# A change to a kernel

A Trainium2 kernel in raw Bass. Each change is traced through the code before it is run; then its result is given, and at the end why.

## The inputs

From the reference program:

~~~python
kernel_name = 'mk_adj_resnorm_d2_adj_512_52d435'
~~~

The reference program's inputs, by name, type and shape:

~~~text
x: float32 [128, 128, 512]
adj: int32 [128, 128, 128]
L0_gnn_W1: float32 [512, 1024]
L0_gnn_att_src1: float32 [4, 256]
L0_gnn_att_dst1: float32 [4, 256]
L0_gnn_b1: float32 [1024]
L0_gnn_W2: float32 [1024, 512]
L0_gnn_att_src2: float32 [1, 512]
L0_gnn_att_dst2: float32 [1, 512]
L0_gnn_b2: float32 [512]
L1_gnn_W: float32 [512, 512]
L1_gnn_a: float32 [1024, 1]
~~~

## The kernel

This version passes the check below. Parts that the changes do not touch are left out, as marked.

~~~python
from contextlib import ExitStack
import concourse.bass as bass
from concourse import mybir
F32 = mybir.dt.float32
F32R = mybir.dt.float32r
BF16 = mybir.dt.bfloat16
I32 = mybir.dt.int32
ALU = mybir.AluOpType
ACT = mybir.ActivationFunctionType
AX = mybir.AxisListType
P = 128
MASKED = -9e15
SLOPE = 0.2
EPS = 1e-5
def resnorm_gat_kernel(nc, x, x_t, adj_t, w1, a_src1, a_dst1, b1, w2, a_src2, a_dst2, b2, w3, a3, out):
    B, N, D = x.shape
    H, F = a_src1.shape
    HF = H * F
    assert N == P and D % P == 0 and F == 256 and D == 512
    KT1, KT2, KT3 = D // P, HF // P, D // P
    C1 = HF + 2 * H
    C1P = C1 // 3
# ... lines 23 to 26 left out
    LOOP_FROM, LOOP_TO, STEPS = 6, B - 4, B + 4
    with ExitStack() as ctx:
        def sb(name, shape, dt=F32):
            return ctx.enter_context(nc.sbuf_tensor(name, shape, dt))
        def sem(name):
            return ctx.enter_context(nc.semaphore(name))
# ... lines 33 to 35 left out
        w1_hi, w1_lo = sb("w1_hi", [P, KT1, C1], F32R), sb("w1_lo", [P, KT1, C1], F32R)
# ... lines 37 to 46 left out
        mask0, mask1 = sb("mask0", [P, 2, N], BF16), sb("mask1", [P, 2, N], BF16)
        mask_t = sb("mask_t", [P, N], BF16)
        att1, att2, att3 = sb("att1", [P, 2 * H]), sb("att2", [P, 2]), sb("att3", [P, 2])
        xl = sb("xl", [P, C1])
        xl_hi, xl_lo = sb("xl_hi", [P, HF], F32R), sb("xl_lo", [P, HF], F32R)
        z1, e1, p1 = sb("z1", [P, H * N]), sb("e1", [P, H * N]), sb("p1", [P, H, N])
        p1_split = sb("p1_split", [P, H, 2, N], F32R)
        nmax1 = sb("nmax1", [P, H])
# ... lines 55 to 58 left out
        ht_hi, ht_lo = sb("ht_hi", [P, HF], F32R), sb("ht_lo", [P, HF], F32R)
# ... lines 60 to 65 left out
        y2, x1 = sb("y2", [P, D]), sb("x1", [P, 2, D])
# ... lines 67 to 69 left out
        z3, e3, p3 = sb("z3", [P, N]), sb("e3", [P, N]), sb("p3", [P, N])
        p3_hi, p3_lo = sb("p3_hi", [P, N], F32R), sb("p3_lo", [P, N], F32R)
        nmax3 = sb("nmax3", [P, 1])
        den3, rden3 = sb("den3", [P, 1]), sb("rden3", [P, 1])
        relu3, x1_relu3, y3 = sb("relu3", [P, D]), sb("x1_relu3", [P, D]), sb("y3", [P, D])
        res = sb("res", [P, 2, D])
        ln2, ln3 = sb("ln2", [P, 16]), sb("ln3", [P, 16])
        wide = ctx.enter_context(nc.psum_tensor("wide", [P, 3, 512], F32))
        pair = ctx.enter_context(nc.psum_tensor("pair", [P, 2, 512], F32))
        heads = ctx.enter_context(nc.psum_tensor("heads", [P, 2, 512], F32))
        score = ctx.enter_context(nc.psum_tensor("score", [P, 512], F32))
# ... lines 81 to 89 left out
        (xt_hi_s, xt_lo_s, x_b2_s, mask_t_s, mask0_s, mask1_s) = map(
            sem, ("xt_hi_s", "xt_lo_s", "x_b2_s", "mask_t_s", "mask0_s", "mask1_s"))
        (xw1_s, bcast1_s, pt1_s, av1_s) = map(sem, ("xw1_s", "bcast1_s", "pt1_s", "av1_s"))
        (hw2_s, bcast2_s, pt2_s, av2_s, x1t_s) = map(sem, ("hw2_s", "bcast2_s", "pt2_s", "av2_s", "x1t_s"))
        (xw3_s, bcast3_s, av3_s) = map(sem, ("xw3_s", "bcast3_s", "av3_s"))
        (att1_s, xl_s, xl_hi_s, xl_lo_s) = map(sem, ("att1_s", "xl_s", "xl_hi_s", "xl_lo_s"))
        (nmax1_s, z1_s, e1_s, p1_s, rden1_s, p1_hi_s, p1_lo_s) = map(
            sem, ("nmax1_s", "z1_s", "e1_s", "p1_s", "rden1_s", "p1_hi_s", "p1_lo_s"))
        (p1_n_s, o_hi_s, o1_s, ex_s, h_s, ht_hi_s, ht_lo_s) = map(sem, ("p1_n_s", "o_hi_s", "o1_s", "ex_s", "h_s", "ht_hi_s", "ht_lo_s"))
        x2_s, wh_s = sem("x2_s"), sem("wh_s")
        (att2_s, x2_hi_s, x2_lo_s, nmax2_s, z2_s, e2_s, p2_s, rden2_s, p2_hi_s, p2_lo_s) = map(
            sem, ("att2_s", "x2_hi_s", "x2_lo_s", "nmax2_s", "z2_s", "e2_s", "p2_s",
                  "rden2_s", "p2_hi_s", "p2_lo_s"))
        (y2_s, bn2_s, mv2_s, ve2_s, lnv2_s, guess2_s, step2_s, factor2_s, rstd2_s, x1_s, x1_hi_s, x1_lo_s) = map(
            sem, ("y2_s", "bn2_s", "mv2_s", "ve2_s", "lnv2_s", "guess2_s", "step2_s", "factor2_s", "rstd2_s",
                  "x1_s", "x1_hi_s", "x1_lo_s"))
        (att3_s, wh_hi_s, wh_lo_s, nmax3_s, z3_s, e3_s, p3_s, rden3_s, p3_hi_s, p3_lo_s) = map(
            sem, ("att3_s", "wh_hi_s", "wh_lo_s", "nmax3_s", "z3_s", "e3_s", "p3_s",
                  "rden3_s", "p3_hi_s", "p3_lo_s"))
        (relu3_s, x1_relu3_s, y3_s, bn3_s, mv3_s, ve3_s, lnv3_s, guess3_s, step3_s, factor3_s, rstd3_s, res_s) = map(
            sem, ("relu3_s", "x1_relu3_s", "y3_s", "bn3_s", "mv3_s", "ve3_s", "lnv3_s", "guess3_s", "step3_s",
                  "factor3_s", "rstd3_s", "res_s"))
        def live(g):
            return not isinstance(g, int) or 0 <= g < B
        def is_step(i, n):
            return isinstance(i, int) and i == n
        def wait(eng, s, g, per=1, short=0):
            if not isinstance(g, int) or g >= 0:
                eng.wait_ge(s, g * per + (per - short))
        def wait_dma(eng, s, g, c):
            if not isinstance(g, int) or g >= 0:
                eng.wait_ge(s[c], 8 * g + (16 - 8 * c))
        def run(eng, step):
            for i in range(LOOP_FROM):
                step(i, i % 2)
            with eng.Fori(LOOP_FROM, LOOP_TO, 2) as i:
                step(i, 0)
                step(i + 1, 1)
            for i in range(LOOP_TO, STEPS):
                step(i, i % 2)
# ... lines 130 to 139 left out
        for w, src, kts, per in ((W1, w1, KT1, 1), (W2, w2, KT2, 2), (W3, w3, KT3, 2)):
# ... lines 141 to 146 left out
        def products_through(u):
            return parts[u][6] + parts[u][2] * len(parts[u][0][5])
        def wait_weight(eng, us):
            eng.wait_ge(w_hi_made, us[-1] + 1)
            eng.wait_ge(w_lo_made, us[-1] + 1)
            eng.wait_ge(wa_hi_made, parts[us[0]][0][0])
            eng.wait_ge(wa_lo_made, parts[us[0]][0][0])
        block = ctx.enter_context(nc.Block())
        @block.sync
        def _(sp):
            def rows(v, n):
                return v.unsqueeze(0).broadcast_to([P, n])
            def load_part(u):
                _w, kt, n, src, raw, before, _ = parts[u]
                if before >= 0:
                    sp.wait_ge(w_hi_made, before + 1)
                    sp.wait_ge(w_lo_made, before + 1)
                    sp.wait_ge(product_made, products_through(before))
                sp.dma_start(raw, src[kt * P:(kt + n) * P, :].rearrange("(t p) n -> p t n", p=P)).then_inc(raw_in[u], 16)
            def load_xt(g, c):
                if live(g):
                    wait(sp, xt_hi_s, g - 2)
                    wait(sp, xt_lo_s, g - 2)
                    sp.dma_start(xt[:, c, :], x_t[g]).then_inc(xt_in[c], 16)
            def load_x(g, c):
                if live(g):
                    wait(sp, x_b2_s, g - 2)
                    sp.dma_start(x_in[:, c, :], x[g]).then_inc(x_in_s[c], 16)
            def load_adj(g, c):
                if live(g):
                    wait(sp, mask_t_s, g - 2)
                    wait(sp, mask1_s, g - 2)
                    sp.dma_start(adj[:, c, :], adj_t[g]).then_inc(adj_in[c], 16)
            def step(i, c):
                load_x(i, c)
                load_xt(i + 2, c)
                load_adj(i + 1, 1 - c)
                if is_step(i, 0):
                    load_part(PARTS3[1])
                g = i - 4
                if live(g):
                    wait(sp, res_s, g)
                    sp.dma_start(out[g], res[:, c, :]).then_inc(res_out[c], 16)
            load_xt(0, 0)
            load_part(0)
            sp.dma_start(a1_rows[0][:, :], rows(a_src1.rearrange("h f -> (h f)"), HF)).then_inc(vectors1_in, 16)
            sp.dma_start(a1_rows[1][:, :], rows(a_dst1.rearrange("h f -> (h f)"), HF)).then_inc(vectors1_in, 16)
            for u in PARTS1[1:]:
                load_part(u)
            sp.dma_start(a2_rows[:, 0, :], rows(a_src2.rearrange("h f -> (h f)"), D)).then_inc(vectors2_in, 16)
            sp.dma_start(a2_rows[:, 1, :], rows(a_dst2.rearrange("h f -> (h f)"), D)).then_inc(vectors2_in, 16)
            sp.dma_start(b1_rows[:, 0:HF], rows(b1, HF)).then_inc(bias_in, 16)
            sp.dma_start(b2_rows[:, :], rows(b2, D)).then_inc(bias_in, 16)
            load_adj(0, 0)
            load_xt(1, 1)
            sp.dma_start(a3_rows[:, :, :].rearrange("p a b -> p (a b)"),
                         rows(a3.rearrange("f o -> (f o)"), 2 * D)).then_inc(vectors3_in, 16)
            for u in (*PARTS2, PARTS3[0]):
                load_part(u)
            run(sp, step)
            for c in range(2):
                sp.wait_ge(res_out[c], 16 * (B // 2))
        @block.tensor
        def _(pe):
            pe.wait_ge(consts_made, 1)
            def split_matmul(dst, k, kts, lhs, rhs, last=None):
                n = 0
                for a, b in ((0, 0), (0, 1), (1, 0)):
                    for ch, d in enumerate(dst):
                        mm = pe.matmul(d, lhs[a], rhs[b](ch), start=(k == 0 and n == 0),
                                       stop=(k == kts - 1 and n == 2), skip_group_check=True)
                    n += 1
                return mm
            def xw1(g, c, kts):
                if not live(g):
                    return
                if kts[0] == 0:
                    if isinstance(g, int) and g == 0:
                        wait_weight(pe, PARTS1)
                    wait(pe, xt_hi_s, g)
                    wait(pe, xt_lo_s, g)
                    wait(pe, wh_s, g - 3)
                    wait(pe, p2_lo_s, g - 2)
                for k in kts:
                    mm = split_matmul(
                        [wide[:, ch, 0:C1P] for ch in range(3)], k, KT1,
                        (xt_hi[:, c, k * P:(k + 1) * P], xt_lo[:, c, k * P:(k + 1) * P]),
                        (lambda ch: w1_hi[:, k, ch * C1P:(ch + 1) * C1P],
                         lambda ch: w1_lo[:, k, ch * C1P:(ch + 1) * C1P]))
                if kts[-1] == KT1 - 1:
                    mm.then_inc(xw1_s, 1)
            def hw2(g, kts):
                if not live(g):
                    return
                if kts[0] == 0:
                    if isinstance(g, int) and g == 0:
                        wait_weight(pe, PARTS2)
                    wait(pe, y2_s, g - 1)
                    wait(pe, z3_s, g - 2)
                for k in kts:
                    if k in (0, KT2 // 2):
                        half = 1 if k == 0 else 0
                        wait(pe, ht_hi_s, g, 2, half)
                        wait(pe, ht_lo_s, g, 2, half)
                    mm = split_matmul(
                        [pair[:, ch, 0:C2P] for ch in range(2)], k, KT2,
                        (ht_hi[:, k * P:(k + 1) * P], ht_lo[:, k * P:(k + 1) * P]),
                        (lambda ch: w2_hi[:, k, ch * C2P:(ch + 1) * C2P],
                         lambda ch: w2_lo[:, k, ch * C2P:(ch + 1) * C2P]))
                if kts[-1] == KT2 - 1:
                    mm.then_inc(hw2_s, 1)
            def xw3(g, kts):
                if not live(g):
                    return
                if kts[0] == 0:
                    if isinstance(g, int) and g == 0:
                        wait_weight(pe, PARTS3)
                    wait(pe, x1_hi_s, g)
                    wait(pe, x1_lo_s, g)
                    if not isinstance(g, int) or g + 2 < B:
                        wait(pe, xl_s, g + 2)
                for k in kts:
                    mm = split_matmul(
                        [wide[:, ch, 0:C2P] for ch in range(2)], k, KT3,
                        (x1_hi[:, k * P:(k + 1) * P], x1_lo[:, k * P:(k + 1) * P]),
                        (lambda ch: w3_hi[:, k, ch * C2P:(ch + 1) * C2P],
                         lambda ch: w3_lo[:, k, ch * C2P:(ch + 1) * C2P]))
                if kts[-1] == KT3 - 1:
                    mm.then_inc(xw3_s, 1)
            def spread(dst, col, n, done):
                for k in range(n):
                    mm = pe.matmul(dst[:, k * N:(k + 1) * N], col[:, k:k + 1].broadcast_to([P, P]), ident[:, :],
                                   is_transpose=True, start=(k == 0), stop=(k == n - 1), skip_group_check=True)
                mm.then_inc(done, 1)
            def bcast1(g):
                if live(g):
                    wait(pe, att1_s, g)
                    wait(pe, p1_lo_s, g - 1)
                    spread(score, att1, H, bcast1_s)
            def bcast2(g):
                if live(g):
                    wait(pe, att2_s, g)
                    wait(pe, x1_lo_s, g - 1)
                    spread(wide[:, 2, :], att2, 1, bcast2_s)
            def bcast3(g):
                if live(g):
                    wait(pe, att3_s, g)
                    spread(pair[:, 1, :], att3, 1, bcast3_s)
            def pt1(g):
                if live(g):
                    wait(pe, p1_n_s, g)
                    for k in range(H):
                        mm = pe.transpose(score[:, k * N:(k + 1) * N], p1_n[:, k, :], ident[:, :])
                    mm.then_inc(pt1_s, 1)
            def pt2(g):
                if live(g):
                    wait(pe, p2_s, g)
                    pe.transpose(wide[:, 2, 0:N], p2[:, :], ident[:, :]).then_inc(pt2_s, 1)
            def av1(g, half):
                if live(g):
                    if half == 0:
                        wait(pe, p1_hi_s, g)
                        wait(pe, p1_lo_s, g)
                        wait(pe, xl_hi_s, g)
                        wait(pe, xl_lo_s, g)
                        wait(pe, y3_s, g - 3)
                    else:
                        wait(pe, o1_s, g, 2, 1)
                    for t in range(4):
                        f = half * 4 + t
                        for n, v in enumerate((xl_hi, xl_lo)):
                            mm = pe.matmul(heads[:, t // 2, (t % 2) * 2 * N:(t % 2 + 1) * 2 * N],
                                           v[:, f * P:(f + 1) * P],
                                           p1_split[:, f * P // F].rearrange("p a b -> p (a b)"),
                                           start=(t % 2 == 0 and n == 0), stop=(t % 2 == 1 and n == 1),
                                           skip_group_check=True)
                    mm.then_inc(av1_s, 1)
            def av_wide(dst, p_hi, p_lo, v_hi, v_lo, done):
                for n, (a, b) in enumerate(((p_hi, v_hi), (p_hi, v_lo), (p_lo, v_hi))):
                    mm = pe.matmul(dst, a[:, :], b[:, 0:D], start=(n == 0), stop=(n == 2))
                mm.then_inc(done, 1)
            def av2(g):
                if live(g):
                    wait(pe, p2_hi_s, g)
                    wait(pe, p2_lo_s, g)
                    wait(pe, x2_hi_s, g)
                    wait(pe, x2_lo_s, g)
                    av_wide(pair[:, 0, :], p2_hi, p2_lo, x2_hi, x2_lo, av2_s)
            def x1t(g, c):
                if live(g):
                    wait(pe, x1_s, g)
                    if not isinstance(g, int) or g + 2 < B:
                        wait(pe, xl_s, g + 2)
                    for k in range(KT3):
                        mm = pe.transpose(wide[:, 2, k * P:(k + 1) * P], x1[:, c, k * P:(k + 1) * P],
                                          ident[:, :])
                    mm.then_inc(x1t_s, 1)
            def av3(g):
                if live(g):
                    wait(pe, p3_hi_s, g)
                    wait(pe, p3_lo_s, g)
                    wait(pe, wh_hi_s, g)
                    wait(pe, wh_lo_s, g)
                    if not isinstance(g, int) or g + 2 < B:
                        wait(pe, o1_s, g + 2, 2)
                    av_wide(heads[:, 0, :], p3_hi, p3_lo, wh_hi, wh_lo, av3_s)
            def step(i, c):
                xw1(i, c, [0])
                av1(i - 1, 1)
                bcast3(i - 3)
                xw1(i, c, [1, 2, 3])
                hw2(i - 1, [0])
                bcast1(i)
                hw2(i - 1, [1, 2, 3, 4])
                x1t(i - 2, c)
                hw2(i - 1, [5])
                av3(i - 3)
                hw2(i - 1, [6, 7])
                xw3(i - 2, [0])
                bcast2(i - 1)
                xw3(i - 2, [1])
                pt1(i)
                xw3(i - 2, [2, 3])
                pt2(i - 1)
                av1(i, 0)
                av2(i - 1)
            run(pe, step)
        @block.scalar
        def _(act):
            act.preload_act_table_set("natural_log_exp_and_others")
            def weight_hi(us):
                for u in us:
                    (_, cols, hi, *_), kt, n, _src, raw, _before, _done = parts[u]
                    act.wait_ge(raw_in[u], 16)
                    act.activation(hi[:, kt:kt + n, 0:cols], raw, ACT.Copy).then_inc(w_hi_made, 1)
            def attention_hi(us):
                _, cols, hi, _lo, wa, _vectors = parts[us[0]][0]
                act.wait_ge(product_made, products_through(us[-1]))
                act.wait_ge(pads_made, 3)
                act.activation(hi[:, :, cols:], wa[:, :, :], ACT.Copy).then_inc(wa_hi_made, 1)
            def wh_copy(g):
                if live(g):
                    wait(act, att3_s, g)
                    wait(act, wh_lo_s, g - 1)
                    wait(act, wh_hi_s, g - 1)
                    act.activation(wh[:, :].rearrange("p (a b) -> p a b", a=2), wide[:, 0:2, 0:C2P],
                                   ACT.Copy).then_inc(wh_s, 1)
            def wh_halves(g):
                if live(g):
                    wait(act, wh_s, g)
                    wait(act, av3_s, g - 1)
                    act.activation(wh_hi[:, :], wh[:, :], ACT.Copy).then_inc(wh_hi_s, 1)
            def exp3(g):
                if live(g):
                    wait(act, e3_s, g)
                    wait(act, nmax3_s, g)
                    wait(act, p3_lo_s, g - 1)
                    wait(act, rden3_s, g - 1)
                    act.activation(p3[:, :], e3[:, :], ACT.Exp, bias=nmax3[:, 0:1],
                                   accum_out=den3[:, 0:1]).then_inc(p3_s, 1)
                    wait(act, rden3_s, g)
                    wait(act, av3_s, g - 1)
                    act.activation(p3_hi[:, :], p3[:, :], ACT.Copy, scale=rden3[:, 0:1]).then_inc(p3_hi_s, 1)
            def x1_halves(g):
                if live(g):
                    wait(act, x1t_s, g)
                    wait(act, xw3_s, g - 1)
                    act.activation(x1_hi[:, :], wide[:, 2, :], ACT.Copy).then_inc(x1_hi_s, 1)
            def ht_halves(g):
                if live(g):
                    for half in range(2):
                        cols = slice(half * 512, (half + 1) * 512)
                        wait(act, h_s, g, 2, 1 - half)
                        wait(act, hw2_s, g - 1)
                        act.activation(ht_hi[:, cols], h[:, cols],
                                       ACT.Copy, bias=-1.0).then_inc(ht_hi_s, 1)
            def xt_halves(g, c):
                if live(g):
                    wait_dma(act, xt_in, g, c)
                    wait(act, xw1_s, g - 2)
                    act.activation(xt_hi[:, c, :], xt[:, c, :], ACT.Copy).then_inc(xt_hi_s, 1)
            def root_guess(g, ln, ve_s, lnv_s, guess_s):
                if live(g):
                    wait(act, ve_s, g)
                    act.activation(ln[:, 9:10], ln[:, 8:9], ACT.Ln).then_inc(lnv_s, 1)
                    wait(act, lnv_s, g)
                    act.activation(ln[:, 10:11], ln[:, 9:10], ACT.Exp, scale=-0.5).then_inc(guess_s, 1)
            def relu_part3(g):
                if live(g):
                    wait(act, av3_s, g)
                    wait(act, x1_relu3_s, g - 1)
                    act.activation(relu3[:, :], heads[:, 0, :], ACT.Relu, scale=1.0 - SLOPE).then_inc(relu3_s, 1)
            def xl_halves(g):
                if live(g):
                    wait(act, xl_s, g)
                    wait(act, av1_s, g - 1, 2)
                    act.activation(xl_hi[:, :], xl[:, 0:HF], ACT.Copy).then_inc(xl_hi_s, 1)
            def exp1(g):
                if live(g):
                    wait(act, e1_s, g)
                    wait(act, nmax1_s, g)
                    wait(act, p1_n_s, g - 1)
                    wait(act, rden1_s, g - 1)
                    for k in range(H):
                        act.activation(p1[:, k, :], e1[:, k * N:(k + 1) * N], ACT.Exp, bias=nmax1[:, k:k + 1],
                                       accum_out=den1[:, k:k + 1]).then_inc(p1_s, 1)
            def p1_halves(g):
                if live(g):
                    wait(act, pt1_s, g)
                    wait(act, av1_s, g - 1, 2)
                    act.activation(p1_split[:, :, 0, :], score[:, :].rearrange("p (k s) -> p k s", k=H),
                                   ACT.Copy).then_inc(p1_hi_s, 1)
            def x2_copy(g):
                if live(g):
# ... lines 461 to 463 left out
                    act.activation(x2[:, :].rearrange("p (a b) -> p a b", a=2), pair[:, :, 0:C2P],
                                   ACT.Copy).then_inc(x2_s, 1)
            def x2_halves(g):
                if live(g):
                    wait(act, x2_s, g)
                    wait(act, av2_s, g - 1)
                    act.activation(x2_hi[:, :], x2[:, :], ACT.Copy).then_inc(x2_hi_s, 1)
            def exp2(g):
                if live(g):
                    wait(act, e2_s, g)
                    wait(act, nmax2_s, g)
                    wait(act, pt2_s, g - 1)
                    wait(act, rden2_s, g - 1)
                    act.activation(p2[:, :], e2[:, :], ACT.Exp, bias=nmax2[:, 0:1],
                                   accum_out=den2[:, 0:1]).then_inc(p2_s, 1)
            def p2_halves(g):
                if live(g):
                    wait(act, pt2_s, g)
                    wait(act, av2_s, g - 1)
                    act.activation(p2_hi[:, :], wide[:, 2, 0:N], ACT.Copy).then_inc(p2_hi_s, 1)
            def heads_hi(g, half):
                if live(g):
                    wait(act, av1_s, g, 2, 1 - half)
                    wait(act, o1_s, g - 1, 2)
                    act.activation(o_hi[:, half * 4:half * 4 + 4, :], heads_parts[:, :, 0, :], ACT.Copy,
                                   bias=1.0).then_inc(o_hi_s, 1)
            def elu_exp(g, half):
                if live(g):
                    cols = slice(half * 512, (half + 1) * 512)
                    wait(act, o1_s, g, 2, 1 - half)
                    wait(act, h_s, g - 1, 2)
                    act.activation(ex[:, cols], o1[:, cols], ACT.Exp, bias=minus_one[:, 0:1]).then_inc(ex_s, 1)
            def step(i, c):
                wh_halves(i - 3)
                xt_halves(i + 1, 1 - c)
                root_guess(i - 2, ln2, ve2_s, lnv2_s, guess2_s)
                ht_halves(i - 1)
                exp3(i - 3)
                xl_halves(i)
                x1_halves(i - 2)
                exp1(i)
                relu_part3(i - 3)
                if is_step(i, 0):
                    attention_hi(PARTS2)
                x2_copy(i - 1)
                x2_halves(i - 1)
                p1_halves(i)
                exp2(i - 1)
                p2_halves(i - 1)
                wh_copy(i - 2)
                heads_hi(i, 0)
                elu_exp(i, 0)
                heads_hi(i, 1)
                elu_exp(i, 1)
                root_guess(i - 3, ln3, ve3_s, lnv3_s, guess3_s)
                if is_step(i, 0):
                    weight_hi(PARTS3[1:])
                if is_step(i, 1):
                    attention_hi(PARTS3)
            xt_halves(0, 0)
            weight_hi(PARTS1)
# ... lines 525 to 529 left out
        def _(dve):
            def attention_columns(us, vectors_in):
                dve.wait_ge(vectors_in, 16 if vectors_in is vectors3_in else 2 * 16)
                for u in us:
                    (_, _cols, _hi, _lo, wa, vectors), kt, n, _src, raw, _before, q = parts[u]
                    dve.wait_ge(raw_in[u], 16)
                    for t in range(n):
                        for j, (vec, at, length) in enumerate(vectors):
                            if q >= len(scratch):
                                dve.wait_ge(product_made, q - len(scratch) + 1)
                            dve.tensor_tensor_reduce(scratch[q % len(scratch)][:, 0:length],
                                                     raw[:, t, at:at + length], vec, 1.0, 0.0, ALU.mult,
                                                     ALU.add, wa[:, kt + t, j:j + 1]).then_inc(product_made, 1)
                            q += 1
            def masked_scores(g, z, src, att, mask, mask_s, bc_s, e_s, z_s, heads_of=1):
                if live(g):
                    wait(dve, bc_s, g)
                    wait(dve, mask_s, g)
                    wait(dve, e_s, g - 1)
                    for k in range(heads_of):
                        last = dve.scalar_tensor_tensor(
                            out=z[:, k * N:(k + 1) * N], in0=src[:, k * N:(k + 1) * N],
                            scalar=att[:, heads_of + k:heads_of + k + 1], in1=mask, op0=ALU.add, op1=ALU.add)
                    last.then_inc(z_s, 1)
            def negative_max(g, e, nmax, e_s, nmax_s, p_s, per):
                if live(g):
                    wait(dve, e_s, g)
                    wait(dve, p_s, g - 1, per)
                    dve.tensor_reduce(nmax, e, AX.X, ALU.max, negate=True).then_inc(nmax_s, 1)
            def leaky(g, z, e, z_s, e_s, p_s, per):
                if live(g):
                    wait(dve, z_s, g)
                    wait(dve, p_s, g - 1, per)
                    dve.scalar_tensor_tensor(out=e, in0=z, scalar=SLOPE, in1=z,
                                             op0=ALU.mult, op1=ALU.max).then_inc(e_s, 1)
            def mask_of(dst, g, c, done):
                wait_dma(dve, adj_in, g, c)
                dve.tensor_scalar(dst, adj[:, c, :], 0.0, MASKED, ALU.is_le, ALU.mult).then_inc(done, 1)
            def make_mask1(g, c):
                if live(g):
                    wait(dve, z3_s, g - 2)
                    mask_of(mask1[:, c, :], g, c, mask1_s)
            def make_mask_t(g, c):
                if live(g):
                    wait(dve, mask0_s, g - 1)
                    mask_of(mask_t[:, :], g, c, mask_t_s)
            def att_wh(g):
                if live(g):
                    wait(dve, xw3_s, g)
                    dve.tensor_copy(att3[:, :], wide[:, 1, S2:S2 + 2]).then_inc(att3_s, 1)
            def sum_heads(g, half):
                if live(g):
                    wait(dve, o_hi_s, g, 2, 1 - half)
                    wait(dve, ex_s, g - 1, 2)
                    wait(dve, h_s, g - 1, 2)
                    dve.tensor_tensor(o1[:, half * 512:(half + 1) * 512].rearrange("p (t n) -> p t n", n=N),
                                      heads_parts[:, :, 1, :], o_hi[:, half * 4:half * 4 + 4, :],
                                      ALU.add).then_inc(o1_s, 1)
            def elu(g, half):
                if live(g):
                    wait(dve, ex_s, g, 2, 1 - half)
                    wait(dve, ht_hi_s, g - 1, 2)
                    wait(dve, ht_lo_s, g - 1, 2)
                    cols = slice(half * 512, (half + 1) * 512)
                    dve.scalar_tensor_tensor(out=h[:, cols], in0=ex[:, cols], scalar=1.0, in1=o1[:, cols],
                                             op0=ALU.min, op1=ALU.max).then_inc(h_s, 1)
            def residual2(g, c):
                if live(g):
                    wait(dve, av2_s, g)
                    wait(dve, x_b2_s, g)
                    wait(dve, rden2_s, g)
                    dve.scalar_tensor_tensor(out=y2[:, :], in0=pair[:, 0, :], scalar=rden2[:, 0:1],
                                             in1=x_b2[:, c, :], op0=ALU.mult, op1=ALU.add).then_inc(y2_s, 1)
            def statistics(g, ln, y, y_s, bn_s):
                if live(g):
                    wait(dve, y_s, g)
                    dve.bn_stats(ln[:, 0:6], y[:, :]).then_inc(bn_s, 1)
            def mean_variance(g, ln, bn_s, mv_s):
                if live(g):
                    dve.wait_ge(bias_in, 2 * 16)
                    wait(dve, bn_s, g)
                    dve.bn_aggr(ln[:, 6:8], ln[:, 0:6]).then_inc(mv_s, 1)
            def add_eps(g, ln, mv_s, ve_s):
                if live(g):
                    wait(dve, mv_s, g)
                    dve.tensor_scalar(ln[:, 8:9], ln[:, 7:8], EPS, None, ALU.add).then_inc(ve_s, 1)
            def newton_step(g, ln, guess_s, step_s):
                if live(g):
                    wait(dve, guess_s, g)
                    dve.scalar_tensor_tensor(out=ln[:, 11:12], in0=ln[:, 10:11], scalar=ln[:, 10:11],
                                             in1=ln[:, 8:9], op0=ALU.mult, op1=ALU.mult).then_inc(step_s, 1)
            def newton_factor(g, ln, step_s, factor_s):
                if live(g):
                    wait(dve, step_s, g)
                    dve.tensor_scalar(ln[:, 12:13], ln[:, 11:12], -0.5, 1.5, ALU.mult,
                                      ALU.add).then_inc(factor_s, 1)
            def newton_root(g, ln, factor_s, rstd_s):
                if live(g):
                    wait(dve, factor_s, g)
                    dve.tensor_tensor(ln[:, 13:14], ln[:, 12:13], ln[:, 10:11], ALU.mult).then_inc(rstd_s, 1)
            def normalise2(g, c):
                if live(g):
                    wait(dve, rstd2_s, g)
                    wait(dve, x1_relu3_s, g - 2)
                    dve.tensor_scalar(x1[:, c, :], y2[:, :], ln2[:, 6:7], ln2[:, 13:14],
                                      ALU.subtract, ALU.mult).then_inc(x1_s, 1)
            def denominator(g, den, rden, p_s, per, used_s, rden_s):
                if live(g):
                    wait(dve, p_s, g, per)
                    wait(dve, used_s, g - 1)
                    dve.reciprocal(rden[:, :], den[:, :]).then_inc(rden_s, 1)
            def p3_rest(g):
                if live(g):
                    wait(dve, p3_hi_s, g)
                    wait(dve, av3_s, g - 1)
                    dve.scalar_tensor_tensor(out=p3_lo[:, :], in0=p3[:, :], scalar=rden3[:, 0:1], in1=p3_hi[:, :],
                                             op0=ALU.mult, op1=ALU.subtract).then_inc(p3_lo_s, 1)
            def x1_rest(g):
                if live(g):
                    wait(dve, x1_hi_s, g)
                    wait(dve, xw3_s, g - 1)
                    dve.tensor_tensor(x1_lo[:, :], wide[:, 2, :], x1_hi[:, :], ALU.subtract).then_inc(x1_lo_s, 1)
            def ht_rest(g, halves):
                if live(g):
                    for half in halves:
                        cols = slice(half * 512, (half + 1) * 512)
                        wait(dve, ht_hi_s, g, 2, 1 - half)
                        wait(dve, hw2_s, g - 1)
                        dve.scalar_tensor_tensor(out=ht_lo[:, cols], in0=h[:, cols], scalar=-1.0,
                                                 in1=ht_hi[:, cols], op0=ALU.add, op1=ALU.subtract).then_inc(ht_lo_s, 1)
            def residual3(g):
                if live(g):
                    wait(dve, x1_relu3_s, g)
                    dve.scalar_tensor_tensor(out=y3[:, :], in0=heads[:, 0, :], scalar=SLOPE, in1=x1_relu3[:, :],
                                             op0=ALU.mult, op1=ALU.add).then_inc(y3_s, 1)
            def normalise3(g, c):
                if live(g):
                    wait(dve, rstd3_s, g)
                    wait_dma(dve, res_out, g - 2, c)
                    dve.tensor_scalar(res[:, c, :], y3[:, :], ln3[:, 6:7], ln3[:, 13:14],
                                      ALU.subtract, ALU.mult).then_inc(res_s, 1)
            def att_xl(g):
                if live(g):
                    wait(dve, xw1_s, g)
                    wait(dve, bcast1_s, g - 1)
                    wait(dve, z1_s, g - 1)
                    dve.tensor_copy(att1[:, :], wide[:, 2, S1:S1 + 2 * H]).then_inc(att1_s, 1)
            def bias_xl(g):
                if live(g):
                    wait(dve, xl_hi_s, g - 1)
                    wait(dve, xl_lo_s, g - 1)
                    dve.tensor_tensor(xl[:, :].rearrange("p (a b) -> p a b", a=3), wide[:, :, 0:C1P],
                                      b1_rows[:, :].rearrange("p (a b) -> p a b", a=3),
                                      ALU.add).then_inc(xl_s, 1)
            def att_h(g):
                if live(g):
                    wait(dve, hw2_s, g)
                    dve.tensor_copy(att2[:, :], pair[:, 1, S2:S2 + 2]).then_inc(att2_s, 1)
            def p1_rest(g):
                if live(g):
                    wait(dve, p1_hi_s, g)
                    wait(dve, av1_s, g - 1, 2)
                    dve.tensor_tensor(p1_split[:, :, 1, :], score[:, :].rearrange("p (k s) -> p k s", k=H),
                                      p1_split[:, :, 0, :], ALU.subtract).then_inc(p1_lo_s, 1)
            def p2_rest(g):
                if live(g):
                    wait(dve, p2_hi_s, g)
                    wait(dve, av2_s, g - 1)
                    dve.tensor_tensor(p2_lo[:, :], wide[:, 2, 0:N], p2_hi[:, :], ALU.subtract).then_inc(p2_lo_s, 1)
            def step(i, c):
                sum_heads(i - 1, 0)
                residual2(i - 2, c)
                elu(i - 1, 0)
                sum_heads(i - 1, 1)
                statistics(i - 2, ln2, y2, y2_s, bn2_s)
                elu(i - 1, 1)
                newton_step(i - 4, ln3, guess3_s, step3_s)
                mean_variance(i - 2, ln2, bn2_s, mv2_s)
                newton_factor(i - 4, ln3, step3_s, factor3_s)
                add_eps(i - 2, ln2, mv2_s, ve2_s)
                masked_scores(i - 3, z3, pair[:, 1, 0:N], att3, mask1[:, 1 - c, :], mask1_s, bcast3_s, e3_s, z3_s)
                newton_root(i - 4, ln3, factor3_s, rstd3_s)
                make_mask1(i - 1, 1 - c)
                leaky(i - 3, z3[:, :], e3[:, :], z3_s, e3_s, p3_s, 1)
                normalise3(i - 4, c)
                negative_max(i - 3, e3[:, :], nmax3[:, :], e3_s, nmax3_s, p3_s, 1)
                newton_step(i - 2, ln2, guess2_s, step2_s)
                ht_rest(i - 1, [0])
                newton_factor(i - 2, ln2, step2_s, factor2_s)
                ht_rest(i - 1, [1])
                newton_root(i - 2, ln2, factor2_s, rstd2_s)
                denominator(i - 3, den3, rden3, p3_s, 1, p3_lo_s, rden3_s)
                att_xl(i)
                bias_xl(i)
                masked_scores(i, z1, score, att1, mask0[:, c, :], mask0_s, bcast1_s, e1_s, z1_s, H)
                p3_rest(i - 3)
                normalise2(i - 2, c)
                leaky(i, z1[:, :], e1[:, :], z1_s, e1_s, p1_s, H)
                negative_max(i, e1[:, :].rearrange("p (k s) -> p k s", k=H), nmax1[:, :], e1_s, nmax1_s, p1_s, H)
                make_mask_t(i + 1, 1 - c)
                if is_step(i, 1):
                    attention_columns(PARTS3[1:], vectors3_in)
                if is_step(i, 0):
                    attention_columns(PARTS2[3:], vectors2_in)
                x1_rest(i - 2)
                denominator(i, den1, rden1, p1_s, H, p1_n_s, rden1_s)
                att_h(i - 1)
                masked_scores(i - 1, z2, wide[:, 2, 0:N], att2, mask0[:, 1 - c, :], mask0_s, bcast2_s, e2_s, z2_s)
                leaky(i - 1, z2[:, :], e2[:, :], z2_s, e2_s, p2_s, 1)
                negative_max(i - 1, e2[:, :], nmax2[:, :], e2_s, nmax2_s, p2_s, 1)
                residual3(i - 3)
                p1_rest(i)
                att_wh(i - 2)
                p2_rest(i - 1)
                denominator(i - 1, den2, rden2, p2_s, 1, y2_s, rden2_s)
                statistics(i - 3, ln3, y3, y3_s, bn3_s)
                mean_variance(i - 3, ln3, bn3_s, mv3_s)
                add_eps(i - 3, ln3, mv3_s, ve3_s)
                if is_step(i, 0):
                    attention_columns(PARTS3[:1], vectors3_in)
            dve.memset(b1_rows[:, HF:C1], 0.0).then_inc(pads_made, 1)
            dve.memset(wa2[:, :, 2:4], 0.0).then_inc(pads_made, 1)
            dve.memset(wa3[:, :, 2:4], 0.0).then_inc(pads_made, 1)
            attention_columns(PARTS1, vectors1_in)
# ... lines 754 to 759 left out
        def _(pool):
# ... lines 761 to 767 left out
            def weight_lo(us):
                for u in us:
                    (_, cols, hi, lo, *_), kt, n, _src, raw, _before, _done = parts[u]
                    pool.wait_ge(w_hi_made, u + 1)
                    pool.tensor_tensor(lo[:, kt:kt + n, 0:cols], raw, hi[:, kt:kt + n, 0:cols],
                                       ALU.subtract).then_inc(w_lo_made, 1)
            def attention_lo(us):
                number, cols, hi, lo, wa, _vectors = parts[us[0]][0]
                pool.wait_ge(wa_hi_made, number)
                pool.tensor_tensor(lo[:, :, cols:], wa[:, :, :], hi[:, :, cols:], ALU.subtract).then_inc(wa_lo_made, 1)
            def residual_bias(g, c):
                if live(g):
                    wait_dma(pool, x_in_s, g, c)
                    wait(pool, y2_s, g - 2)
                    pool.tensor_tensor(x_b2[:, c, :], x_in[:, c, :], b2_rows[:, :], ALU.add).then_inc(x_b2_s, 1)
            def residual_relu(g, c):
                if live(g):
                    wait(pool, relu3_s, g)
                    wait(pool, x1_s, g)
                    wait(pool, y3_s, g - 1)
                    pool.tensor_tensor(x1_relu3[:, :], x1[:, c, :], relu3[:, :], ALU.add).then_inc(x1_relu3_s, 1)
            def make_mask0(g, c):
                if live(g):
                    wait(pool, mask_t_s, g)
                    wait(pool, z2_s, g - 2)
                    pool.tensor_tensor(mask0[:, c, :], mask_t[:, :], not_eye[:, :], ALU.mult).then_inc(mask0_s, 1)
            def xl_rest(g):
# ... lines 795 to 819 left out
            def step(i, c):
                wh_rest(i - 3)
                xt_rest(i + 1, 1 - c)
                residual_bias(i - 1, 1 - c)
                xl_rest(i)
                normalise_p1(i)
                residual_relu(i - 3, 1 - c)
                x2_rest(i - 1)
                make_mask0(i + 1, 1 - c)
                if is_step(i, 0):
                    attention_lo(PARTS2)
                    weight_lo(PARTS3)
                if is_step(i, 1):
                    attention_lo(PARTS3)
# ... lines 834 to 841 left out
def kernel(x, adj, L0_gnn_W1, L0_gnn_att_src1, L0_gnn_att_dst1, L0_gnn_b1, L0_gnn_W2, L0_gnn_att_src2,
# ... lines 843 to 847 left out
    B, N, D = x.shape
# ... lines 849 to 858 left out
    for name, a in given.items():
        a = np.ascontiguousarray(a)
        arrays[f"in_{name}"] = a
        args[name] = nc.dram_tensor(f"in_{name}", a.shape, mybir.dt.from_np(a.dtype), kind="ExternalInput").ap()
    args["out"] = nc.dram_tensor("out", (B, N, D), F32, kind="ExternalOutput").ap()
# ... lines 864 to 867 left out
~~~

## The check

Each version is built for the chip and then run in the instruction-level simulator with its race detector on. The run must end, and the outputs must be finite and agree with the reference within bounds. A version can fail by a data race, a semaphore race, a deadlock, NaN or inf, wrong values, a read of memory that it has not written, or a refusal by the build. The simulator fills memory that was never written with NaN and refuses most reads of bytes that still belong to an earlier tile.

## Change 1, to the kernel above

~~~diff
--- before.py
+++ after.py
@@ -209,18 +209,17 @@
         @block.tensor
         def _(pe):
             pe.wait_ge(consts_made, 1)
-            def split_matmul(dst, k, kts, lhs, rhs, last=None):
-                n = 0
-                for a, b in ((0, 0), (0, 1), (1, 0)):
+            def split_matmul(dst, k, kts, lhs, rhs, products=(0, 1, 2)):
+                for n in products:
+                    a, b = ((0, 0), (0, 1), (1, 0))[n]
                     for ch, d in enumerate(dst):
                         mm = pe.matmul(d, lhs[a], rhs[b](ch), start=(k == 0 and n == 0),
                                        stop=(k == kts - 1 and n == 2), skip_group_check=True)
-                    n += 1
                 return mm
-            def xw1(g, c, kts):
+            def xw1(g, c, kts, products=(0, 1, 2)):
                 if not live(g):
                     return
-                if kts[0] == 0:
+                if kts[0] == 0 and products[0] == 0:
                     if isinstance(g, int) and g == 0:
                         wait_weight(pe, PARTS1)
                     wait(pe, xt_hi_s, g)
@@ -232,7 +231,7 @@
                         [wide[:, ch, 0:C1P] for ch in range(3)], k, KT1,
                         (xt_hi[:, c, k * P:(k + 1) * P], xt_lo[:, c, k * P:(k + 1) * P]),
                         (lambda ch: w1_hi[:, k, ch * C1P:(ch + 1) * C1P],
-                         lambda ch: w1_lo[:, k, ch * C1P:(ch + 1) * C1P]))
+                         lambda ch: w1_lo[:, k, ch * C1P:(ch + 1) * C1P]), products)
                 if kts[-1] == KT1 - 1:
                     mm.then_inc(xw1_s, 1)
             def hw2(g, kts):
@@ -291,6 +290,8 @@
             def bcast3(g):
                 if live(g):
                     wait(pe, att3_s, g)
+                    if not isinstance(g, int) or g + 1 < B:
+                        wait(pe, x2_s, g + 1)
                     spread(pair[:, 1, :], att3, 1, bcast3_s)
             def pt1(g):
                 if live(g):
@@ -351,15 +352,14 @@
                         wait(pe, o1_s, g + 2, 2)
                     av_wide(heads[:, 0, :], p3_hi, p3_lo, wh_hi, wh_lo, av3_s)
             def step(i, c):
-                xw1(i, c, [0])
+                xw1(i, c, [0], (0, 1))
                 av1(i - 1, 1)
-                bcast3(i - 3)
+                xw1(i, c, [0], (2,))
                 xw1(i, c, [1, 2, 3])
                 hw2(i - 1, [0])
                 bcast1(i)
-                hw2(i - 1, [1, 2, 3, 4])
+                hw2(i - 1, [1, 2, 3, 4, 5])
                 x1t(i - 2, c)
-                hw2(i - 1, [5])
                 av3(i - 3)
                 hw2(i - 1, [6, 7])
                 xw3(i - 2, [0])
@@ -369,6 +369,7 @@
                 xw3(i - 2, [2, 3])
                 pt2(i - 1)
                 av1(i, 0)
+                bcast3(i - 2)
                 av2(i - 1)
             run(pe, step)
         @block.scalar
@@ -412,22 +413,21 @@
                     wait(act, x1t_s, g)
                     wait(act, xw3_s, g - 1)
                     act.activation(x1_hi[:, :], wide[:, 2, :], ACT.Copy).then_inc(x1_hi_s, 1)
-            def ht_halves(g):
-                if live(g):
-                    for half in range(2):
-                        cols = slice(half * 512, (half + 1) * 512)
-                        wait(act, h_s, g, 2, 1 - half)
-                        wait(act, hw2_s, g - 1)
-                        act.activation(ht_hi[:, cols], h[:, cols],
-                                       ACT.Copy, bias=-1.0).then_inc(ht_hi_s, 1)
+            def ht_halves(g, half):
+                if live(g):
+                    cols = slice(half * 512, (half + 1) * 512)
+                    wait(act, h_s, g, 2, 1 - half)
+                    wait(act, hw2_s, g - 1)
+                    act.activation(ht_hi[:, cols], h[:, cols], ACT.Copy, bias=-1.0).then_inc(ht_hi_s, 1)
             def xt_halves(g, c):
                 if live(g):
                     wait_dma(act, xt_in, g, c)
                     wait(act, xw1_s, g - 2)
                     act.activation(xt_hi[:, c, :], xt[:, c, :], ACT.Copy).then_inc(xt_hi_s, 1)
-            def root_guess(g, ln, ve_s, lnv_s, guess_s):
+            def root_guess(g, ln, ve_s, rstd_s, lnv_s, guess_s):
                 if live(g):
                     wait(act, ve_s, g)
+                    wait(act, rstd_s, g - 1)
                     act.activation(ln[:, 9:10], ln[:, 8:9], ACT.Ln).then_inc(lnv_s, 1)
                     wait(act, lnv_s, g)
                     act.activation(ln[:, 10:11], ln[:, 9:10], ACT.Exp, scale=-0.5).then_inc(guess_s, 1)
@@ -494,11 +494,17 @@
                     wait(act, h_s, g - 1, 2)
                     act.activation(ex[:, cols], o1[:, cols], ACT.Exp, bias=minus_one[:, 0:1]).then_inc(ex_s, 1)
             def step(i, c):
+                heads_hi(i - 1, 0)
                 wh_halves(i - 3)
+                elu_exp(i - 1, 0)
+                heads_hi(i - 1, 1)
+                ht_halves(i - 1, 0)
+                elu_exp(i - 1, 1)
+                exp3(i - 3)
+                root_guess(i - 2, ln2, ve2_s, rstd2_s, lnv2_s, guess2_s)
+                root_guess(i - 4, ln3, ve3_s, rstd3_s, lnv3_s, guess3_s)
+                ht_halves(i - 1, 1)
                 xt_halves(i + 1, 1 - c)
-                root_guess(i - 2, ln2, ve2_s, lnv2_s, guess2_s)
-                ht_halves(i - 1)
-                exp3(i - 3)
                 xl_halves(i)
                 x1_halves(i - 2)
                 exp1(i)
@@ -511,11 +517,6 @@
                 exp2(i - 1)
                 p2_halves(i - 1)
                 wh_copy(i - 2)
-                heads_hi(i, 0)
-                elu_exp(i, 0)
-                heads_hi(i, 1)
-                elu_exp(i, 1)
-                root_guess(i - 3, ln3, ve3_s, lnv3_s, guess3_s)
                 if is_step(i, 0):
                     weight_hi(PARTS3[1:])
                 if is_step(i, 1):
@@ -576,6 +577,7 @@
             def att_wh(g):
                 if live(g):
                     wait(dve, xw3_s, g)
+                    wait(dve, z3_s, g - 1)
                     dve.tensor_copy(att3[:, :], wide[:, 1, S2:S2 + 2]).then_inc(att3_s, 1)
             def sum_heads(g, half):
                 if live(g):
@@ -598,34 +600,41 @@
                     wait(dve, av2_s, g)
                     wait(dve, x_b2_s, g)
                     wait(dve, rden2_s, g)
+                    wait(dve, x1_s, g - 1)
                     dve.scalar_tensor_tensor(out=y2[:, :], in0=pair[:, 0, :], scalar=rden2[:, 0:1],
                                              in1=x_b2[:, c, :], op0=ALU.mult, op1=ALU.add).then_inc(y2_s, 1)
-            def statistics(g, ln, y, y_s, bn_s):
+            def statistics(g, ln, y, y_s, mv_s, bn_s):
                 if live(g):
                     wait(dve, y_s, g)
+                    wait(dve, mv_s, g - 1)
                     dve.bn_stats(ln[:, 0:6], y[:, :]).then_inc(bn_s, 1)
-            def mean_variance(g, ln, bn_s, mv_s):
+            def mean_variance(g, ln, bn_s, done_s, mv_s):
                 if live(g):
                     dve.wait_ge(bias_in, 2 * 16)
                     wait(dve, bn_s, g)
+                    wait(dve, done_s, g - 1)
                     dve.bn_aggr(ln[:, 6:8], ln[:, 0:6]).then_inc(mv_s, 1)
-            def add_eps(g, ln, mv_s, ve_s):
+            def add_eps(g, ln, mv_s, step_s, ve_s):
                 if live(g):
                     wait(dve, mv_s, g)
+                    wait(dve, step_s, g - 1)
                     dve.tensor_scalar(ln[:, 8:9], ln[:, 7:8], EPS, None, ALU.add).then_inc(ve_s, 1)
-            def newton_step(g, ln, guess_s, step_s):
+            def newton_step(g, ln, guess_s, factor_s, step_s):
                 if live(g):
                     wait(dve, guess_s, g)
+                    wait(dve, factor_s, g - 1)
                     dve.scalar_tensor_tensor(out=ln[:, 11:12], in0=ln[:, 10:11], scalar=ln[:, 10:11],
                                              in1=ln[:, 8:9], op0=ALU.mult, op1=ALU.mult).then_inc(step_s, 1)
-            def newton_factor(g, ln, step_s, factor_s):
+            def newton_factor(g, ln, step_s, rstd_s, factor_s):
                 if live(g):
                     wait(dve, step_s, g)
+                    wait(dve, rstd_s, g - 1)
                     dve.tensor_scalar(ln[:, 12:13], ln[:, 11:12], -0.5, 1.5, ALU.mult,
                                       ALU.add).then_inc(factor_s, 1)
-            def newton_root(g, ln, factor_s, rstd_s):
+            def newton_root(g, ln, factor_s, done_s, rstd_s):
                 if live(g):
                     wait(dve, factor_s, g)
+                    wait(dve, done_s, g - 1)
                     dve.tensor_tensor(ln[:, 13:14], ln[:, 12:13], ln[:, 10:11], ALU.mult).then_inc(rstd_s, 1)
             def normalise2(g, c):
                 if live(g):
@@ -660,6 +669,7 @@
             def residual3(g):
                 if live(g):
                     wait(dve, x1_relu3_s, g)
+                    wait(dve, res_s, g - 1)
                     dve.scalar_tensor_tensor(out=y3[:, :], in0=heads[:, 0, :], scalar=SLOPE, in1=x1_relu3[:, :],
                                              op0=ALU.mult, op1=ALU.add).then_inc(y3_s, 1)
             def normalise3(g, c):
@@ -684,6 +694,7 @@
             def att_h(g):
                 if live(g):
                     wait(dve, hw2_s, g)
+                    wait(dve, z2_s, g - 1)
                     dve.tensor_copy(att2[:, :], pair[:, 1, S2:S2 + 2]).then_inc(att2_s, 1)
             def p1_rest(g):
                 if live(g):
@@ -699,34 +710,33 @@
             def step(i, c):
                 sum_heads(i - 1, 0)
                 residual2(i - 2, c)
+                leaky(i - 3, z3[:, :], e3[:, :], z3_s, e3_s, p3_s, 1)
                 elu(i - 1, 0)
+                negative_max(i - 3, e3[:, :], nmax3[:, :], e3_s, nmax3_s, p3_s, 1)
+                statistics(i - 2, ln2, y2, y2_s, mv2_s, bn2_s)
                 sum_heads(i - 1, 1)
-                statistics(i - 2, ln2, y2, y2_s, bn2_s)
+                mean_variance(i - 2, ln2, bn2_s, x1_s, mv2_s)
+                ht_rest(i - 1, [0])
+                add_eps(i - 2, ln2, mv2_s, step2_s, ve2_s)
+                make_mask1(i - 1, 1 - c)
                 elu(i - 1, 1)
-                newton_step(i - 4, ln3, guess3_s, step3_s)
-                mean_variance(i - 2, ln2, bn2_s, mv2_s)
-                newton_factor(i - 4, ln3, step3_s, factor3_s)
-                add_eps(i - 2, ln2, mv2_s, ve2_s)
-                masked_scores(i - 3, z3, pair[:, 1, 0:N], att3, mask1[:, 1 - c, :], mask1_s, bcast3_s, e3_s, z3_s)
-                newton_root(i - 4, ln3, factor3_s, rstd3_s)
-                make_mask1(i - 1, 1 - c)
-                leaky(i - 3, z3[:, :], e3[:, :], z3_s, e3_s, p3_s, 1)
-                normalise3(i - 4, c)
-                negative_max(i - 3, e3[:, :], nmax3[:, :], e3_s, nmax3_s, p3_s, 1)
-                newton_step(i - 2, ln2, guess2_s, step2_s)
-                ht_rest(i - 1, [0])
-                newton_factor(i - 2, ln2, step2_s, factor2_s)
-                ht_rest(i - 1, [1])
-                newton_root(i - 2, ln2, factor2_s, rstd2_s)
                 denominator(i - 3, den3, rden3, p3_s, 1, p3_lo_s, rden3_s)
                 att_xl(i)
                 bias_xl(i)
+                newton_step(i - 2, ln2, guess2_s, factor2_s, step2_s)
+                newton_step(i - 4, ln3, guess3_s, factor3_s, step3_s)
+                newton_factor(i - 2, ln2, step2_s, rstd2_s, factor2_s)
+                ht_rest(i - 1, [1])
+                newton_root(i - 2, ln2, factor2_s, x1_s, rstd2_s)
                 masked_scores(i, z1, score, att1, mask0[:, c, :], mask0_s, bcast1_s, e1_s, z1_s, H)
-                p3_rest(i - 3)
                 normalise2(i - 2, c)
                 leaky(i, z1[:, :], e1[:, :], z1_s, e1_s, p1_s, H)
+                p3_rest(i - 3)
                 negative_max(i, e1[:, :].rearrange("p (k s) -> p k s", k=H), nmax1[:, :], e1_s, nmax1_s, p1_s, H)
+                newton_factor(i - 4, ln3, step3_s, rstd3_s, factor3_s)
                 make_mask_t(i + 1, 1 - c)
+                newton_root(i - 4, ln3, factor3_s, res_s, rstd3_s)
+                normalise3(i - 4, c)
                 if is_step(i, 1):
                     attention_columns(PARTS3[1:], vectors3_in)
                 if is_step(i, 0):
@@ -742,9 +752,10 @@
                 att_wh(i - 2)
                 p2_rest(i - 1)
                 denominator(i - 1, den2, rden2, p2_s, 1, y2_s, rden2_s)
-                statistics(i - 3, ln3, y3, y3_s, bn3_s)
-                mean_variance(i - 3, ln3, bn3_s, mv3_s)
-                add_eps(i - 3, ln3, mv3_s, ve3_s)
+                statistics(i - 3, ln3, y3, y3_s, mv3_s, bn3_s)
+                mean_variance(i - 3, ln3, bn3_s, res_s, mv3_s)
+                masked_scores(i - 2, z3, pair[:, 1, 0:N], att3, mask1[:, c, :], mask1_s, bcast3_s, e3_s, z3_s)
+                add_eps(i - 3, ln3, mv3_s, step3_s, ve3_s)
                 if is_step(i, 0):
                     attention_columns(PARTS3[:1], vectors3_in)
             dve.memset(b1_rows[:, HF:C1], 0.0).then_inc(pads_made, 1)
~~~

### Trace

1. Diff in order.
- `split_matmul`/`xw1` take `products`; banks `wide` 0-2, `xw1_s`.
- `bcast3` gains `x2_s` at g+1; writes `pair` bank 1.
- PE step: xw1 k=0 split around `av1(i-1,1)`; hw2 k=5 ahead of `x1t`; `bcast3(i-2)` between `av1(i,0)` and `av2(i-1)`.
- ACT: `ht_halves` per half; `root_guess` waits `rstd_s` g-1; heads/elu work of g=i-1 opens the step; ln3 guess becomes g=i-4.
- DVE: added waits on z3_s, x1_s, mv, step, factor, rstd, res_s, z2_s; reordered step; z3 scores become `masked_scores(i-2)` with `mask1[:, c]`.

2. Are the xw1 products complete? k=0 issues n=0,1, then n=2. `start=(k == 0 and n == 0)` is true once for each of three banks; `stop` stays at k=3, n=2. The middle `av1(i-1,1)` writes `heads`, another bank set, so the `has_written` bits of `wide` survive (the Trainium skill's PSUM page limits a first_mm clear to its own bank). The (2,) call skips waits already passed on the same queue, and has `kts[-1]=0`, so `xw1_s` rises once per g.

3. Can `bcast3(i-2)` overwrite something in `pair` bank 1? Its earlier content is hw2(i-1). Readers: `att_h(i-1)` and `x2_copy(i-1)`. `bcast2(i-1)`, earlier on PE, waits `att2_s` g=i-1; `wait(pe, x2_s, g + 1)` covers the copy. For g=B-1 no hw2(B) exists, and the guard skips the wait. Bank 1 then holds the transpose until `masked_scores(i-2)` reads it; `av2(i-1)` writes bank 0 only. The next hw2, g=i at step i+1, waits `z3_s` g-2 = i-2, precisely that read. Numbers: step 2, bcast3(0), z3_s becomes 1; step 3, hw2(2) waits z3_s>=1. Closed. hw2(1) at step 2 has no earlier live bcast3, but `y2_s` g=0 follows av2(0), which waited x2_hi_s and hence x2_s.

4. Does the z3 read use the right mask slot? g=i-2 has the parity of i; `make_mask1(i-1,1-c)` wrote g into its own parity slot one step earlier. Overwriting g-2 waits `z3_s` g-2. At step 5, mask1 for g=4 goes to slot 0 and waits z3_s>=3, reached at the end of step 4. `att3` rewriting waits `z3_s` g-1; that z3 waited bcast3_s, so both readers are done. z3 itself: `wait(dve, e_s, g - 1)`, leaky(i-3) at the start of step i.

5. Heads on ACT one step later: does anything overwrite `heads`? In step i av1(i-1,1) waits o1 half 0, which waited o_hi half 0. Then av1(i,0) must follow o1(i-1) half 1. For i>=3 av3(i-3) waits `o1_s` g+2 = i-1 in full. For i=1,2 av3 is not live: av1(1,0) waits p1_hi_s(1), and on ACT `p1_halves(1)` comes after `elu_exp(0,1)`, which waited o1_s>=2. Closed by that semaphore chain. ACT and DVE reads of one heads bank are parted by `o_hi_s` and, for the next half, `av1_s`, whose matmul waited o1. Relu3 and residual3 are parted by `x1_relu3_s`.

6. ln scratch, g to g+1. Columns 0:6 are protected by mv; 6:8 by x1_s or res_s; 8 by step_s (step waits guess, guess follows Ln); 9 and 10 by rstd; 11 by factor; 12 by rstd; 13 by x1_s/res_s. At step i the ln3 order is newton_step(i-4), factor, root, normalise3(i-4), residual3(i-3), statistics(i-3), mean_variance(i-3), add_eps(i-3). Each g-1 value is produced earlier on the queue. add_eps(i-3) comes after root_guess(i-4) through step3_s(i-4). y2 and y3 are guarded by x1_s and res_s g-1.

7. Deadlock, middle step i=8. ACT: heads_hi(7,0) needs av1_s 15 from step 7. wh_halves(5) needs wh_s(5), made in step 7. elu_exp(7,0) needs the first DVE item. heads_hi(7,1) needs av1(7,1), after o1 half 0. ht_halves(7,0) needs elu(7,0), behind residual2(6) and leaky(5), both fed by step 7. elu_exp(7,1) needs sum_heads(7,1), behind negative_max(5) and statistics(6). exp3(5) needs nmax3(5), then rden3(5) in the middle: DVE reaches it through ht_rest half 0 and elu(7,1), both fed by ACT items before exp3. p3_hi also needs av3(4), from step 7. No cycle.

8. Next, ACT root_guess(6) needs ve2(6), before `denominator(5)`; root_guess(4) needs ve3(4) from step 7 and rstd3(3) from step 7. DVE att_xl/bias_xl(8) need xw1(8), behind only av1(7,1) on PE. ht_rest(7,[1]) needs ht_halves(7,1). masked_scores(8) needs bcast1(8), behind hw2(7,[0]), which needs half 0 only. hw2 k=4,5 need both ht halves, made before normalise2(6), so x1t(6) does not invert anything.

9. Tail of the step: att_wh(6) needs xw3(6), before pt2 on PE; DVE reaches it after p1_rest(8), fed by pt1(8). av1(8,0) needs y3_s(5) and p1_lo_s(8), both ahead of att_wh. bcast3(6) needs att3_s(6) and x2_s(7); ACT does x2_copy(7) before p1_halves. av2(7) needs p2_lo_s(7), which DVE makes before z3. So z3(6) waits for nothing behind it. SP: out(4) waits res_s(4); the next loads come later, but needed adj(9) precedes it.

10. Ends and counts. Step 0: all g<0 calls drop out; ACT reaches `weight_hi(PARTS3[1:])` without heads waits. Last step B+3: root_guess(B-1), newton, normalise3(B-1) run; z3(B-1) at B+1, leaky at B+2, guess at B+3. Each g runs once. In the Fori i>=6, the lowest new wait is i-5=1, positive. LOOP_TO=B-4 keeps g+1, g+2 below B.

11. p3_rest moved behind leaky(i): p3_lo still precedes av3(i-3) demand; exp3(i-2) waits p3_lo_s. h, ex, o1, ht waits persist with the split function: ht_hi_s rises to 2g+1, then 2g+2. WAR on wide: xw1(i+1) waits wh_s(i-2), p2_lo_s(i-1).

12. Left out: waits inside x2_copy, wh_rest, xl_rest, xt_rest, x2_rest, normalise_p1; not judged. New operands are only existing slices on the same engines.

13. Forecast: no fault found. The riskiest access is the early transpose into `pair[:, 1, :]`; it is closed by `wait(pe, x2_s, g + 1)`, bcast2's `att2_s`, and hw2's `z3_s` g-2. A pass is expected.

Verdict before the run: it passes the check (chance of passing: 88 in 100).

### Result

The version passed the check.

## Why change 1 passed

A near version failed with a data race:

~~~text
RaceCondition: Single-core race (core 0)
WRITE(y3) without proper synchronization with prior op READ(y3) which is DVE instruction #6108, but this WRITE is only synchronized with DVE instructions through #6107.
Prior Instruction I-5146 : DVE TensorScalarPtr wait:S[res_out_1]>=992 out=[dt.float32@res_set+512:[[1024, 128], [1, 512]]] in=[dt.float32@y3_set:[[512, 128], [1, 512]], dt.float32@ln3_set+6:[[16, 128], [1, 1]], dt.float32@ln3_set+13:[[16, 128], [1, 1]]] op0=AluOpType.subtract reverse0=False op1=AluOpType.mult reverse1=False apply_transpose=False is_tensor_scalar_addr=False is_scalar_tensor_tensor=False is_tensor_tensor_scan=False negate_second_output=False  update:S[res_s]++1
[cut]
~~~

From that version to this one (the hunks that bear on the fault; 7 others are left out):

~~~diff
--- before.py
+++ after.py
@@ -662,4 +670,5 @@
                 if live(g):
                     wait(dve, x1_relu3_s, g)
+                    wait(dve, res_s, g - 1)
                     dve.scalar_tensor_tensor(out=y3[:, :], in0=heads[:, 0, :], scalar=SLOPE, in1=x1_relu3[:, :],
                                              op0=ALU.mult, op1=ALU.add).then_inc(y3_s, 1)
@@ -712,17 +724,17 @@
                 att_xl(i)
                 bias_xl(i)
-                newton_step(i - 2, ln2, guess2_s, step2_s)
-                newton_step(i - 4, ln3, guess3_s, step3_s)
+                newton_step(i - 2, ln2, guess2_s, factor2_s, step2_s)
+                newton_step(i - 4, ln3, guess3_s, factor3_s, step3_s)
+                newton_factor(i - 2, ln2, step2_s, rstd2_s, factor2_s)
+                ht_rest(i - 1, [1])
+                newton_root(i - 2, ln2, factor2_s, x1_s, rstd2_s)
                 masked_scores(i, z1, score, att1, mask0[:, c, :], mask0_s, bcast1_s, e1_s, z1_s, H)
-                newton_factor(i - 2, ln2, step2_s, factor2_s)
+                normalise2(i - 2, c)
+                leaky(i, z1[:, :], e1[:, :], z1_s, e1_s, p1_s, H)
                 p3_rest(i - 3)
-                newton_root(i - 2, ln2, factor2_s, rstd2_s)
-                leaky(i, z1[:, :], e1[:, :], z1_s, e1_s, p1_s, H)
-                ht_rest(i - 1, [1])
                 negative_max(i, e1[:, :].rearrange("p (k s) -> p k s", k=H), nmax1[:, :], e1_s, nmax1_s, p1_s, H)
-                normalise2(i - 2, c)
-                newton_factor(i - 4, ln3, step3_s, factor3_s)
+                newton_factor(i - 4, ln3, step3_s, rstd3_s, factor3_s)
                 make_mask_t(i + 1, 1 - c)
-                newton_root(i - 4, ln3, factor3_s, rstd3_s)
+                newton_root(i - 4, ln3, factor3_s, res_s, rstd3_s)
                 normalise3(i - 4, c)
                 if is_step(i, 1):
@@ -737,14 +749,12 @@
                 negative_max(i - 1, e2[:, :], nmax2[:, :], e2_s, nmax2_s, p2_s, 1)
                 residual3(i - 3)
+                p1_rest(i)
                 att_wh(i - 2)
-                p1_rest(i)
                 p2_rest(i - 1)
                 denominator(i - 1, den2, rden2, p2_s, 1, y2_s, rden2_s)
+                statistics(i - 3, ln3, y3, y3_s, mv3_s, bn3_s)
+                mean_variance(i - 3, ln3, bn3_s, res_s, mv3_s)
                 masked_scores(i - 2, z3, pair[:, 1, 0:N], att3, mask1[:, c, :], mask1_s, bcast3_s, e3_s, z3_s)
-                statistics(i - 3, ln3, y3, y3_s, bn3_s)
-                leaky(i - 2, z3[:, :], e3[:, :], z3_s, e3_s, p3_s, 1)
-                mean_variance(i - 3, ln3, bn3_s, mv3_s)
-                negative_max(i - 2, e3[:, :], nmax3[:, :], e3_s, nmax3_s, p3_s, 1)
-                add_eps(i - 3, ln3, mv3_s, ve3_s)
+                add_eps(i - 3, ln3, mv3_s, step3_s, ve3_s)
                 if is_step(i, 0):
                     attention_columns(PARTS3[:1], vectors3_in)
~~~

The weakest place is the reuse of `y3`. `normalise3(g-1)` reads it and `residual3(g)` overwrites it, both on DVE in the same step. The rule behind the message: on DVE, without a wait or an explicit drain that proves the earlier read complete, queue order does not count.

In the old order `negative_max(i - 3, ...)` and `p3_rest(i - 3)` followed `normalise3`. Their increments led through `av3`, `relu3_s` and `x1_relu3_s` to `residual3`. The near version puts both ahead of `normalise3`. While i-1 is live, `att_h(i - 1)`, then `bcast2` and the scores' and `leaky` waits, still prove the read done. In the drain steps those calls vanish.

The message fits that. `S[res_out_1]>=992` is 8*123+8, so the reader is `normalise3(125)` at i=129, and the writer is likely `residual3(126)`. B=128 is an inference. DVE order was proven only through #6107, likely the `newton_root` whose `rstd3_s` the reader waited on, one short of #6108.

`wait(dve, res_s, g - 1)` in `residual3` names that read directly. The other waits that change 1 adds on DVE and ACT do the same for `y2`, the `ln` columns, `att2` and `att3`, and the one in `bcast3` guards `pair` bank 1; what each alone would prevent was not run.

On a chip. No chip run of this version is shown, and a pass in the simulator leaves that open.

The trace in hindsight. The forecast was right. Step 6 decided it: "y2 and y3 are guarded by x1_s and res_s g-1" names the very wait that the near version lacks. It did not work out that the drain steps are where only this wait remains. The pass settles, for the simulator, the early `bcast3` of steps 3 and 4 and the cycle search of steps 7 to 9. Step 12 set aside the waits inside left-out helpers without guessing. Step 6 rested on printed lines only.

To carry over. When a software-pipelined DVE order is changed, find for each single buffer the wait that proves the previous item's last read complete, and redo that for the drain steps, where calls for dead items take their indirect ordering with them.
